# A change to a kernel

A Trainium2 kernel in Tile. Each change is traced through the code before it is run; then its result is given, and at the end why.

## The inputs

From the reference program:

~~~python
kernel_name = 'mk_adj_preln_d1_adj_768_0c56ca'
def setup_inputs(seed: int = 0):
    np.random.seed(seed)
    _w = jnp.asarray
    def _rec_inputs():
        import jax
        import jax.numpy as jnp
        _gk = jax.random.key(seed)
        x = -0.0001538 + 1 * jax.random.normal(jax.random.fold_in(_gk, 1), (128, 128, 768), jnp.float32)
        _a = jax.random.bernoulli(jax.random.fold_in(_gk, 2), 0.125, (128, 128, 128))
        _af = _a.astype(jnp.float32)
        _af = _af * jax.random.uniform(jax.random.fold_in(_gk, 3), (128, 128, 128), jnp.float32, 0.05, 0.999992)
        adj = _af
        return x, adj
    x, adj = _rec_inputs()
    def _L0_gnn_setup():
        import jax, jax.numpy as jnp
        import numpy as np
        B, N, D, H = (8, 1024, 768, 12)
        HD = D // H
        def _split_heads(x):
            b, n, _ = x.shape
            return x.reshape(b, n, H, HD).transpose(0, 2, 1, 3)
        key = jax.random.key(seed)
        ks = jax.random.split(key, 10)
        input_graph = jax.random.normal(ks[0], (B, N, D), dtype=jnp.float32)
        u = jax.random.uniform(ks[1], (B, N, N), dtype=jnp.float32)
        keep = jax.random.uniform(ks[2], (B, N, N)) < 0.15
        adj = jnp.where(keep, u, 0.0)
        s = 1.0 / np.sqrt(D)
        Wq = jax.random.normal(ks[3], (D, D), dtype=jnp.float32) * s
        bq = jnp.zeros((D,), dtype=jnp.float32)
        Wk = jax.random.normal(ks[4], (D, D), dtype=jnp.float32) * s
        bk = jnp.zeros((D,), dtype=jnp.float32)
        Wv = jax.random.normal(ks[5], (D, D), dtype=jnp.float32) * s
        bv = jnp.zeros((D,), dtype=jnp.float32)
        beta = jnp.asarray(0.1, dtype=jnp.float32)
        return {'input_graph': input_graph, 'adj': adj, 'Wq': Wq, 'bq': bq, 'Wk': Wk, 'bk': bk, 'Wv': Wv, 'bv': bv, 'beta': beta}
    _L0_gnn_all = _L0_gnn_setup()
    _L0_gnn_in = {k: v for k, v in _L0_gnn_all.items() if k in ('Wq', 'bq', 'Wk', 'bk', 'Wv', 'bv', 'beta', )}
    del _L0_gnn_all
    return {
        "x": x,
        "adj": adj,
        "L0_gnn_Wq": _L0_gnn_in["Wq"],
        "L0_gnn_bq": _L0_gnn_in["bq"],
        "L0_gnn_Wk": _L0_gnn_in["Wk"],
        "L0_gnn_bk": _L0_gnn_in["bk"],
        "L0_gnn_Wv": _L0_gnn_in["Wv"],
        "L0_gnn_bv": _L0_gnn_in["bv"],
        "L0_gnn_beta": _L0_gnn_in["beta"],
    }
~~~

## The kernel

This version passes the check below. Parts that the changes do not touch are left out, as marked.

~~~python
import math
from collections import deque
from contextlib import ExitStack
import concourse.bass as bass
import concourse.tile as tile
from concourse import mybir
from concourse.masks import make_identity
from concourse._compat import with_exitstack
F32 = mybir.dt.float32
I32 = mybir.dt.int32
U8 = mybir.dt.uint8
AF = mybir.ActivationFunctionType
ALU = mybir.AluOpType
AX = mybir.AxisListType
P = 128
HEADS = 12
GRP = 4
EPS = 1e-5
MASKED = -9000000000000000.0
SCORE_CAP = 60.0
BIAS_CAP = 20.0
SUM_CAP = 1e15
TINY = 1e-30
# ... lines 24 to 37 left out
):
    nc = tc.nc
    keep = ctx.enter_context(tc.tile_pool(name="keep", bufs=1))
    bad = keep.tile([1, 1], I32, name="bad")
# ... lines 42 to 46 left out
PRODUCTS = (
# ... lines 48 to 63 left out
SUMS_A = (
# ... lines 65 to 68 left out
SUMS_B = (
# ... lines 70 to 76 left out
PREPARED = (
# ... lines 78 to 82 left out
SC_AT = 1
WARM = 13
ZORDER = (1, 0, 3, 5, 2, 7, 10, 6, 11, 13, 4, 9, 14, 8, 12)
QORDER = (4, 0, 1, 8, 2, 3, 5, 6, 7, 10, 9, 11, 13, 12, 14)
LORDER = (1, 4, 0, 8, 5, 2, 10, 3, 6, 7, 13, 9, 11, 12, 14)
ORDER = {"qk0": ZORDER, "v": ZORDER, "qk1": QORDER}
RING = 5
RESIDENT = (3, 7, 10, 14, 18, 22, 25, 29, 33, 37, 40, 44)
SPOT = ("S7", "S0", "S5", "S14", "S11", "S6", "S1", "S9", "S10", "S2")
LAG = {("v", 8): 4, ("v", 12): 5}
ZONES = (5, 1, 2, 3, 4, 0, 6)
LEFT = (6, 2, 1, 4, 3, 5, 0)
RIGHT = (3, 4, 2, 0, 1, 5, 6)
@with_exitstack
def direct(ctx, tc, x, adj, wq, bq, wk, bk, wv, bv, beta, out, bad):
    nc = tc.nc
    B, N, D = x.shape
    HD = D // HEADS
    NC = D // P
    NG = B // GRP
    W = GRP * N
    H2 = W // 2
    VH = D // 2
    VE = HD + 1
    ISCALE = math.sqrt(HD)
    SQ = 32
    NB = P // SQ
    QD = D // NB
    assert N == P and 2 * HD == P and B % GRP == 0 and W == 512 and NC == 6 and GRP == 4
    const = ctx.enter_context(tc.tile_pool(name="const", bufs=1))
    work = ctx.enter_context(tc.tile_pool(name="work", bufs=4))
    stat = ctx.enter_context(tc.tile_pool(name="stat", bufs=4))
    dram = ctx.enter_context(tc.tile_pool(name="dram", bufs=1, space=bass.MemoryType.DRAM))
    psum = ctx.enter_context(tc.tile_pool(name="psum", bufs=1, space=bass.MemoryType.PSUM))
    pairs = deque(psum.tile([P, 2, W], F32, name=f"pair{i}") for i in range(4))
    take, give = pairs.popleft, pairs.append
    xg, xp, A, full, wide, biasT, vt, qk = {}, {}, {}, {}, {}, {}, {}, {}
    RAW = NC * 6 * P
    sbig = const.tile([P, 2 * RAW + 2 * D + 2 * P], F32, name="sbig")
    def flat(lo, hi):
        return sbig[:, lo:hi]
    def block(i):
        return flat(7 * P * i, 7 * P * (i + 1)).rearrange("p (z n) -> p z n", n=P)
    spare = 7 * P * (len(SPOT) + 1)
    half_homes = [flat(spare + i * D // 2, spare + (i + 1) * D // 2) for i in range(2)]
    def home_x(G, r):
        if (G, r) in ((0, 0), (1, 1)):
            t = flat(2 * RAW, 2 * RAW + 2 * D).rearrange("p (m f) -> p m f", f=QD)
        else:
            t = work.tile([P, 2 * NB, QD], F32, tag="x", name=f"x_{G}_{r}", bufs=1)
        xp[G, r] = t
        for g in range(2):
            xg[G, 2 * r + g] = t[:, g * NB:(g + 1) * NB, :]
        return t
    def load_x(G, r):
        home_x(G, r)
        src = x[G * GRP + 2 * r:G * GRP + 2 * r + 2].rearrange("g (b i) (a f) -> a i (g b) f", i=SQ, a=NB)
        for a in range(NB):
            nc.sync.dma_start(xp[G, r][a * SQ:(a + 1) * SQ], src[a])
    home_x(0, 0)
    for g in range(2):
        t = xg[0, g]
        for h, engine in enumerate((nc.sync, nc.scalar)):
            rows = slice(h * HD, (h + 1) * HD)
            engine.dma_start(t[rows].rearrange("p b f -> p (b f)"), x[g, rows])
    spot = 2 * RAW + 2 * D
    ident = flat(spot, spot + P)
    make_identity(nc, ident)
    mean8 = flat(spot + P, spot + 2 * P).rearrange("p (a i) -> p a i", i=SQ)
    nhalf = const.tile([P, 1], F32, name="nhalf")
    nc.gpsimd.memset(nhalf, -0.5)
    ones = const.tile([P, 1], F32, name="ones")
    nc.gpsimd.memset(ones, 1.0)
    masked = const.tile([P, 1], F32, name="masked")
    nc.gpsimd.memset(masked, MASKED)
    beta_s = const.tile([P, 1], F32, name="beta_s")
    NS = 2 * NG + 1
    seen = const.tile([P, NS], F32, name="seen")
    over = const.tile([P, NS + 24], F32, name="over")
    nc.gpsimd.memset(seen, 0.0)
    vring = [const.tile([P, 2 * GRP, VE], F32, name=f"v{i}") for i in range(6)]
    nv = [0]
    wt = {}
    rows_of = {}
    for name, w in (("q", wq), ("k", wk), ("v", wv)):
        rows_of[name] = w.rearrange("(a c j) n -> a j c n", a=NB, j=SQ)
    def load_cols(engine, t, name, at, chunks=slice(0, NC)):
        for a in range(NB):
            engine.dma_start(t[a * SQ:(a + 1) * SQ], rows_of[name][a][:, chunks, at:at + t.shape[-1]])
    def raw_qk(u, t, parts, engines=(nc.sync, nc.sync)):
        v = t.rearrange("p (c i j n) -> p c i j n", c=NC, i=2, j=3)
        for lo, hi in parts:
            for i, name in enumerate(("q", "k")):
                load_cols(engines[i], v[:, :, i, lo:hi].rearrange("p c j n -> p c (j n)"), name, (lo + 3 * u) * P)
        for k in range(3):
            for j in range(3):
                wt[f"qk{u}", f"B{k}{j}"] = v[:, 2 * k:2 * k + 2, :, j]
    def raw_v():
        t = flat(RAW, RAW + NC * 4 * P).rearrange("p (c n) -> p c n", c=NC)
        own = flat(RAW + NC * 4 * P, 2 * RAW).rearrange("p (c n) -> p c n", c=NC)
        load_cols(nc.sync, t, "v", 0)
        load_cols(nc.sync, own, "v", 4 * P)
        for k in range(3):
            for j in range(3):
                b = t[:, :, j * 2 * P:(j + 1) * 2 * P] if j < 2 else own
                wt["v", f"B{k}{j}"] = b[:, 2 * k:2 * k + 2].rearrange("p c (i n) -> p c i n", i=2)
    sequence = [(sl, n) for sl in ("qk0", "v", "qk1") for n in ORDER[sl]]
    resident = {key: const.tile([P, 7, P], F32, name=f"res_{key[0]}_{key[1]}") for key in (sequence[at] for at in RESIDENT)}
    kept, tz = {}, {}
    def quarters(t):
        return t[:, 0:6].rearrange("p (c z) n -> p c z n", c=2)[:, :, 0:2]
    def prepare(sl):
        def home(name):
            n = [i for i, p in enumerate(PRODUCTS) if p[1] == name][0]
            if (sl, n) in resident:
                return resident[sl, n]
            return work.tile([P, 7, P], F32, tag="T", name=f"prep_{sl}_{n}", bufs=RING)
        def rest(n, t, b11, b12, b22):
            nc.vector.tensor_tensor(t[:, 6], b12, b11, ALU.subtract)
            nc.vector.tensor_tensor(t[:, 2], b22, b12, ALU.add)
            nc.gpsimd.tensor_tensor(t[:, 4], t[:, 1], t[:, 6], ALU.add)
            nc.gpsimd.tensor_tensor(t[:, 5], t[:, 0], t[:, 4], ALU.subtract)
            if (sl, n) not in resident:
                k = kept[sl, n] = dram.tile([P, 7, P], F32, name=f"kept_{sl}_{n}")
                nc.sync.dma_start(k, t)
        made = {}
        def sums(name):
            for out, a, b, sign in SUMS_B:
                if out == name:
                    if out not in made:
                        made[out] = home(out)
                    at = [quarters(made[q]) if q in made else wt[sl, q] for q in (a.strip("-"), b)]
                    op = ALU.add if sign > 0 else ALU.subtract
                    if a[0] == "-":
                        nc.vector.scalar_tensor_tensor(quarters(made[out]), at[0], -1.0, at[1], op0=ALU.mult, op1=op)
                    else:
                        nc.vector.tensor_tensor(quarters(made[out]), at[0], at[1], op)
        def finish(name):
            n = [i for i, p in enumerate(PRODUCTS) if p[1] == name][0]
            if name in made:
                t = made[name]
                rest(n, t, t[:, 3], t[:, 4], t[:, 1])
            else:
                t, b = home(name), wt[sl, name]
                for z, c, i in ((3, 1, 0), (0, 0, 0), (1, 0, 1)):
                    nc.scalar.copy(t[:, z], b[:, c, i])
                rest(n, t, b[:, 1, 0], b[:, 1, 1], b[:, 0, 1])
        steps = []
        for first, then_finish in PREPARED:
            for name in first:
                steps.append(lambda name=name: sums(name))
            for name in then_finish:
                steps.append(lambda name=name: finish(name))
        return steps
    def order_of(G, sl):
        return LORDER if G == NG - 1 and sl == "qk1" else ORDER[sl]
# ... lines 239 to 241 left out
    def load_T():
        if nt[0] < len(ring):
            G, sl, n = ring[nt[0]]
            nt[0] += 1
            t = tz[G, sl, n] = work.tile([P, 7, P], F32, tag="T", name=f"T_{G}_{sl}_{n}", bufs=RING)
            nc.sync.dma_start(t, kept[sl, n])
# ... lines 248 to 251 left out
    tables = const.tile([P, 1], F32, name="tables")
    loaded = nc.scalar.activation(tables, nhalf, AF.Relu)
    beta_c = const.tile([P, 1], F32, name="beta_c")
    nc.scalar.dma_start(beta_c, beta[None, :].to_broadcast([P, 1]))
    bqk = const.tile([P, 3, NC], F32, name="bqk")
    bqk_rows = work.tile([2 * NC, P], F32, tag="xo", name="bqk_rows", bufs=3)
    nc.scalar.dma_start(bqk_rows[0:NC], bq.rearrange("(c p) -> c p", p=P))
    nc.scalar.dma_start(bqk_rows[NC:2 * NC], bk.rearrange("(c p) -> c p", p=P))
    bv_b = const.tile([P, D], F32, name="bv_b")
    st, pm, rstd, shift = {}, {}, {}, {}
    def stats(G, g):
        if G not in st:
            st[G] = work.tile([P, GRP * NB, nc.vector.BN_STATS_DIM], F32, tag="xo", name=f"st_{G}", bufs=3)
        for b in range(NB):
            nc.vector.bn_stats(st[G][:, g * NB + b, :], xg[G, g][:, b, :])
    def halves(G, lo, hi, n):
        return st[G].rearrange("p b (h m) -> p b h m", h=2)[:, lo:hi, :, n]
    def moments_1(G, lo, hi):
        n = hi - lo
        bank = pm[G, lo, "bank"] = take()
        pm[G, lo] = bank[:, 0, 0:4 * n].rearrange("p (s b h) -> p s b h", s=2, h=2)
        for q in range(0, P, HD):
            nc.tensor.matmul(pm[G, lo][q:q + HD, 0], mean8.rearrange("p a i -> p (a i)")[:, q:q + HD],
                             halves(G, lo, hi, 1), start=True, stop=True)
        mean = stat.tile([P, n], F32, tag="mean", name=f"mean_{G}_{lo}", bufs=1)
        nc.vector.tensor_reduce(mean, pm[G, lo][:, 0], AX.X, ALU.add)
        d = stat.tile([P, n, 2], F32, tag="dev", name=f"dev_{G}_{lo}", bufs=1)
        nc.vector.tensor_tensor(d, halves(G, lo, hi, 1), mean[:, :, None].to_broadcast([P, n, 2]), ALU.add)
        nc.vector.tensor_tensor(d, d, d, ALU.mult)
        nc.vector.scalar_tensor_tensor(d, halves(G, lo, hi, 2), 2.0 / QD, d, op0=ALU.mult, op1=ALU.add)
        return mean, d
    def moments_2(G, lo, hi, mean, d):
        n = hi - lo
        for q in range(0, P, HD):
            nc.tensor.matmul(pm[G, lo][q:q + HD, 1], mean8.rearrange("p a i -> p (a i)")[:, q:q + HD], d,
                             start=True, stop=True)
        ve = stat.tile([P, n], F32, tag="ve", name=f"ve_{G}_{lo}", bufs=1)
        nc.vector.tensor_reduce(ve, pm[G, lo][:, 1], AX.X, ALU.add)
        give(pm[G, lo, "bank"])
        nc.vector.tensor_scalar(ve, ve, -1.0, EPS, op0=ALU.mult, op1=ALU.add)
        r = stat.tile([P, n], F32, tag="rstd", name=f"rstd_{G}_{lo}", bufs=1)
        nc.gpsimd.tensor_tensor(r, ve, nhalf.to_broadcast([P, n]), ALU.pow)
        t = stat.tile([P, n], F32, tag="shift", name=f"shift_{G}_{lo}", bufs=1)
        shifted = nc.gpsimd.tensor_tensor(t, mean, r, ALU.mult)
        for b in range(lo, hi):
            rstd[G, b], shift[G, b] = r[:, b - lo:b - lo + 1], t[:, b - lo:b - lo + 1]
        return shifted
    rows = {}
    def load_half(G, n):
        g, h = n // 2, n % 2
        if G == 2 or n % 3 == 2:
            t = work.tile([P, VH], F32, tag="adj", name=f"half_{G}_{g}_{h}", bufs=1)
        else:
            t = half_homes[n % 3]
        rows[G, g, h] = t
        nc.sync.dma_start(t, x[G * GRP + g, :, h * VH:(h + 1) * VH])
    def half_stats(G, n):
        g, h = n // 2, n % 2
        if n == 0:
            rows[G] = stat.tile([P, GRP, 2, nc.vector.BN_STATS_DIM], F32, tag="strow", name=f"strow_{G}", bufs=1)
            rows[G, "mv"] = stat.tile([P, GRP, nc.vector.BN_AGGR_DIM], F32, tag="mvrow", name=f"mvrow_{G}", bufs=1)
        nc.vector.bn_stats(rows[G][:, g, h, :], rows.pop((G, g, h)))
        if h:
            nc.vector.bn_aggr(rows[G, "mv"][:, g, :], rows[G][:, g])
    def row_moments(G):
        mv = rows[G, "mv"]
        ve = stat.tile([P, GRP], F32, tag="verow", name=f"verow_{G}", bufs=1)
        nc.vector.tensor_scalar(ve, mv[:, :, 1], EPS, None, op0=ALU.add)
        mean = stat.tile([P, GRP], F32, tag="meanrow", name=f"meanrow_{G}", bufs=1)
        nc.vector.tensor_scalar(mean, mv[:, :, 0], -1.0, None, op0=ALU.mult)
        t = stat.tile([P, 2, GRP], F32, tag="row2", name=f"row2_{G}", bufs=1)
        nc.gpsimd.tensor_tensor(t[:, 0], ve, nhalf.to_broadcast([P, GRP]), ALU.pow)
        nc.gpsimd.tensor_tensor(t[:, 1], mean, t[:, 0], ALU.mult)
        to = stat.tile([P, NB, 2, GRP], F32, tag="block2", name=f"block2_{G}", bufs=1)
        turned = dram.tile([SQ, NB, 2 * GRP], F32, name=f"turned_{G}")
        later(lambda: nc.sync.dma_start(turned.rearrange("i b s -> b i s"), t.rearrange("p s g -> p (s g)")), 5)
        later(lambda: nc.sync.dma_start(to.rearrange("p b s g -> p (b s g)"),
                                        turned.rearrange("i b s -> i (b s)")[None].to_broadcast([NB, SQ, NB * 2 * GRP])), 8)
        for g in range(GRP):
            for b in range(NB):
                rstd[G, g * NB + b], shift[G, g * NB + b] = to[:, b, 0, g:g + 1], to[:, b, 1, g:g + 1]
    def norm(G, g, lo=0, hi=NB):
        for b in range(lo, hi):
            t = xg[G, g][:, b, :]
            n = g * NB + b
            nc.scalar.activation(t, t, AF.Relu, bias=shift[G, n], scale=rstd[G, n])
    def home_A(G, name):
        t = wide[G, name] = work.tile([P, 2 * GRP, P], F32, tag=name, name=f"{name}_{G}", bufs=1 + (name[1] == "0"))
        full[G, name] = t[:, 0:7]
        A[G, name] = t[:, GRP:2 * GRP].rearrange("p (c g) n -> p c (g n)", c=2)
        return A[G, name]
    def to_hT(G, r, k):
        t = home_A(G, f"A{r}{k}")
        src = xp[G, r].rearrange("p m (c j) -> p c m j", c=NC)[:, 2 * k:2 * k + 2]
        return nc.vector.transpose(t.rearrange("p c (m i) -> p c m i", i=SQ), src)
    def sum_acts(G, name):
        _, a, b, sign = [row for row in SUMS_A if row[0] == name][0]
        t = full[G, name] = block(SPOT.index(name))
        nc.vector.tensor_tensor(t, full[G, a], full[G, b], ALU.add if sign > 0 else ALU.subtract)
    def inner(G, name):
        t = wide[G, name]
        e = nc.gpsimd
        e.tensor_tensor(t[:, 0:2], t[:, 7:8].to_broadcast([P, 2, P]), t[:, 5:7], ALU.subtract)
        e.tensor_tensor(t[:, 2], t[:, 6], t[:, 0], ALU.subtract)
        e.tensor_tensor(t[:, 3], t[:, 4], t[:, 2], ALU.subtract)
    def load_adj(G):
        t = work.tile([P, GRP, NB, SQ], F32, tag="adj", name=f"adj_{G}", bufs=1)
        src = adj[G * GRP:(G + 1) * GRP].rearrange("g (b i) (a j) -> a i (g b) j", i=SQ, a=NB)
        for a in range(NB):
            nc.sync.dma_start(t[a * SQ:(a + 1) * SQ].rearrange("p g b j -> p (g b) j"), src[a])
        return t
    turned = {}
    def bias_steps(G):
        raw = turned.pop((G, "raw")).rearrange("p g b j -> p g (b j)")
        t = biasT[G] = work.tile([P, GRP, N], F32, tag="biasT", name=f"biasT_{G}", bufs=2)
        nc.vector.transpose(t, raw)
        nc.scalar.activation(raw, raw, AF.Square, scale=beta_s)
        yield
        nc.vector.tensor_reduce(seen[:, NG + G:NG + G + 1], raw.rearrange("p g n -> p (g n)"), AX.X, ALU.max)
        yield
        nc.vector.tensor_scalar(raw, t, 0.0, 0.0, op0=ALU.is_gt, op1=ALU.is_equal)
        nc.vector.tensor_scalar(t, t, beta_c, BIAS_CAP * ISCALE, op0=ALU.mult, op1=ALU.min)
        yield
        nc.vector.copy_predicated(t, raw.bitcast(I32), masked[:, :, None].to_broadcast([P, GRP, N]))
    banks = {}
    between, deferred, weighing, trailing = deque(), deque(), deque(), deque()
    def later(f, slots=1):
        while len(deferred) < slots:
            deferred.append([])
        deferred[slots - 1].append(f)
    def overdue():
        if deferred:
            for f in deferred.popleft():
                f()
    def turn():
        while between and next(between[0], None) is None:
            between.popleft()
    homes = deque(const.tile([P, 7, P], F32, name=f"home{i}") for i in range(6))
    home_of = {}
    def home_qk(G, sl, r, j, zones=False):
        t = home_of[G, sl, r, j] = homes.popleft()
        return t if zones else t[:, 0:4].rearrange("p (i g) n -> p i (g n)", i=2)
    def leave(*key):
        homes.append(home_of.pop(key))
    def side(G, u, r, j, i, g):
        t = qk[G, f"qk{u}", r, j]
        if t.shape[1] == 2:
            return t[:, i, g * N:(g + 1) * N]
        return t[:, (3, 4, 0, 6)[2 * g + i], :]
    left = {}
    def product_z(G, sl, n):
        an, bn, chain, uses = PRODUCTS[n]
        mine = [i for i in order_of(G, sl) if PRODUCTS[i][2] == chain]
        first = n == mine[0]
# ... lines 406 to 411 left out
        for at, z in enumerate(ZONES):
# ... lines 413 to 422 left out
        for (r, j), sign in uses:
            key = (G, sl, r, j)
            op = ALU.add if sign > 0 else ALU.subtract
            if key not in qk:
                left[key] = sum(k == (r, j) for q in PRODUCTS for k, _ in q[3])
                t = qk[key] = home_qk(*key, zones=True)
                if sl == "v":
                    bias = bv_b[:, j * 2 * P:(j + 1) * 2 * P].rearrange("p (i n) -> p i n", i=2)
                    nc.scalar.activation(t[:, 0:5], p[:, 0:5], AF.Copy, scale=float(sign))
                    nc.vector.tensor_tensor(t[:, 5:7], bias, p[:, 5:7], op)
                else:
                    oc = j + 3 * int(sl[2])
                    nc.scalar.activation(t[:, 0:5], p[:, 0:5], AF.Copy, scale=float(sign))
                    for at, of in ((5, 0), (6, 2)):
                        nc.scalar.activation(t[:, at], p[:, at], AF.Identity, bias=bqk[:, of, oc:oc + 1],
                                             scale=float(sign))
            else:
                t = qk[key]
                nc.vector.tensor_tensor(t, t, p[:, 0:7], op)
            left[key] -= 1
# ... lines 443 to 447 left out
    def decode(G, sl, r, j, e=nc.gpsimd):
        t = qk[G, sl, r, j]
        def twice(z):
            return t[:, z:z + 1].to_broadcast([P, 2, P])
# ... lines 452 to 459 left out
        def heads(z):
            return t[:, z].rearrange("p (h d) -> p h d", d=HD)
# ... lines 462 to 470 left out
    def load_xo(G, oc):
        t = xo[G, oc] = work.tile([P, GRP, P], F32, tag="xo", name=f"xo_{G}_{oc}", bufs=3)
        nc.sync.dma_start(t, x[G * GRP:(G + 1) * GRP, :, oc * P:(oc + 1) * P].rearrange("g n d -> n g d"))
    masking = deque()
    def scores(G, u, j):
# ... lines 476 to 486 left out
        def mask():
            e = es[G, oc] = work.tile([P, 2, W], F32, tag="e", name=f"e_{G}_{oc}", bufs=3)
            bias = biasT[G].rearrange("p g n -> p (g n)")[:, None].to_broadcast([P, 2, W])
            nc.vector.scalar_tensor_tensor(e, ps, SCORE_CAP * ISCALE, bias, op0=ALU.min, op1=ALU.add)
            give(ps)
            trailing.append(lambda: nc.scalar.activation(e, e, AF.Exp, scale=1.0 / ISCALE))
        masking.append(mask)
    sums, weighed = {}, {}
    def weigh(G, oc, pa, o):
        n = pa.shape[1]
        if G not in sums:
            sums[G] = stat.tile([P, 6, 2, 2, 4], F32, tag="sm", name=f"sm_{G}", bufs=1)
# ... lines 499 to 509 left out
        def divide():
            for r in range(n):
                for b in range(4):
                    nc.scalar.activation(o[:, r, b, 0:HD], pa[:, r, b, 0:HD], AF.Copy, scale=t[:, 1, r, b:b + 1])
        return divide
    def attend(G, oc, behind=4):
        between.append(attend_steps(G, oc, behind))
# ... lines 517 to 533 left out
        def leave_pair():
            nc.scalar.copy(o.rearrange("p r b e -> p r (b e)"), pair[:, :, 0:4 * VE])
            give(pair)
            later(lambda: trailing.append(weigh(G, oc, o, o)), 2)
        weighing.append(leave_pair)
        def add():
            nc.vector.tensor_tensor(t, t.rearrange("p g (i d) -> p g i d", i=2),
                                    o[:, :, :, 0:HD].rearrange("p r (g i) d -> p (r g) i d", i=2), ALU.add)
        def send():
            nc.sync.dma_start(out[G * GRP:(G + 1) * GRP, :, oc * P:(oc + 1) * P].rearrange("g n d -> n g d"), t)
# ... lines 544 to 547 left out
    def scores_half(G, oc, r):
        u, j = oc // 3, oc % 3
        g0 = G * GRP + 2 * r
        t = xo[G, oc, r] = work.tile([P, 2, P], F32, tag="xo", name=f"xo_{G}_{oc}_{r}", bufs=3)
# ... lines 552 to 560 left out
        e = es[G, oc, r] = work.tile([P, 2, 2, N], F32, tag="e", name=f"e_{G}_{oc}_{r}", bufs=3)
        bias = biasT[G][:, 2 * r:2 * r + 2, :].rearrange("p g n -> p (g n)")[:, None].to_broadcast([P, 2, H2])
# ... lines 563 to 565 left out
        nc.scalar.activation(e2, e2, AF.Exp, scale=1.0 / ISCALE)
    def attend_half(G, oc, r, late):
        if "o" not in left:
            left["o"] = work.tile([P, 2 * NB, QD], F32, tag="x", name="o_last", bufs=1).rearrange("p m f -> p (m f)")
            left["at"] = 0
        o = left["o"][:, left["at"]:left["at"] + 2 * P].rearrange("p (b d) -> p b d", d=HD)
        left["at"] += 2 * P
        bank = take()
        pa = bank[:, 0, 0:4 * VE].rearrange("p (b e) -> p b e", e=VE)
        for i in range(2):
            for g in range(2):
                h = 2 * oc + i
                for q in range(0, P, HD):
                    nc.tensor.matmul(pa[q:q + HD, 2 * g + i, :], es[G, oc, r][:, i, g, q:q + HD],
                                     vt[G, "v", r, h // 4][:, 4 * g + h % 4, :], start=True, stop=True)
        t = xo[G, oc, r]
        g0 = G * GRP + 2 * r
        def send():
            nc.sync.dma_start(out[g0:g0 + 2, :, oc * P:(oc + 1) * P].rearrange("g n d -> n g d"), t)
        if not late:
            weigh(G, oc, pa[:, None], o[:, None])()
            give(bank)
            nc.vector.tensor_add(t, t, o.rearrange("p (b j) d -> p b (j d)", j=2))
            send()
            return
        at = NS + 8 * (oc - 3)
        m = stat.tile([P, 2, 4], F32, tag="smhalf", name=f"sm_{G}_{oc}_{r}", bufs=3)
        nc.vector.tensor_scalar(m[:, 0], pa[:, :, HD], TINY, None, op0=ALU.max)
        nc.vector.reciprocal(m[:, 1], m[:, 0])
        for b in range(2):
            nc.scalar.activation(o[:, b], pa[:, b, 0:HD], AF.Copy, scale=m[:, 1, b:b + 1])
        nc.vector.tensor_scalar(over[:, at:at + 4], pa[:, :, HD], SUM_CAP, None, op0=ALU.is_ge)
        nc.vector.tensor_scalar(over[:, at + 4:at + 8], pa[:, :, HD], 1.0 / SUM_CAP, None, op0=ALU.is_le)
        for b in range(2, 4):
            to = t[:, b // 2, (b % 2) * HD:(b % 2 + 1) * HD]
            nc.vector.scalar_tensor_tensor(to, pa[:, b, 0:HD], m[:, 1, b:b + 1], to, op0=ALU.mult, op1=ALU.add)
        give(bank)
        nc.vector.tensor_add(t[:, 0], t[:, 0], o[:, 0:2].rearrange("p j d -> p (j d)"))
        send()
    def trail():
        while trailing:
            trailing.popleft()()
    def behind_product(at, todo):
        pending = [masking.popleft() for _ in range(len(masking))]
        for f in todo.get(at, ()):
            f()
        for f in pending:
            f()
        while weighing:
            weighing.popleft()()
        overdue()
    def run(products, todo):
        for at, steps in enumerate(products):
            next(steps)
            behind_product(at, todo)
            next(steps)
            trail()
            for f in todo.get((at, "post"), ()):
                f()
    def slice_z(G, sl, todo):
        run([product_z(G, sl, n) for n in order_of(G, sl)], todo)
    def plain_slice(G, sl, todo, rows=(0, 1)):
        n = 0
        row0 = None
        for r in rows:
            for j in range(3):
                row0 = last if (r, j) == (1, 0) and sl == "qk0" else row0
                bank = take()
                p = bank[:, :, 0:H2]
                parts = (slice(0, N), slice(N, H2)) if sl == "qk0" and r == j == 0 else (slice(0, H2),)
                for at, k in [(at, k) for at in parts for k in range(3)]:
                    a, b = A[G, f"A{r}{k}"], wt[sl, f"B{k}{j}"]
                    for i in range(2):
                        for c in range(2):
                            lhs, rhs = b[:, c, i], a[:, c, at]
                            if sl == "v":
                                lhs, rhs = a[:, c, i * N:(i + 1) * N], b[:, c].rearrange("p i n -> p (i n)")
                            for q in range(0, P, HD) if sl == "qk1" else (slice(0, P),):
                                q = slice(q, q + HD) if sl == "qk1" else q
                                with ExitStack() as behind:
                                    if sl == "qk0" and r == 1:
                                        behind.enter_context(tc.issue_after(row0.ins))
                                    last = nc.tensor.matmul(p[q, i, at], lhs[:, q], rhs, start=(k == 0 and c == 0),
                                                            stop=(c == 1), skip_group_check=True)
                            turn()
                    if at is not parts[-1]:
                        if k == 2:
                            with tc.issue_after(last.ins):
                                second()
                        continue
                    if k == 2:
                        if sl == "v":
                            t = vt[G, sl, r, j] = vring[nv[0] % len(vring)]
                            nv[0] += 1
                            bias = bv_b[:, j * 2 * P:(j + 1) * 2 * P].rearrange("p (h d) -> p h d", d=HD)
                            nc.vector.tensor_tensor(
                                t.rearrange("p (g h) e -> p g h e", g=2)[:, :, :, 0:HD],
                                bias[:, None, :, :].to_broadcast([P, 2, 4, HD]),
                                p.rearrange("p g (h d) -> p g h d", d=HD), ALU.add)
                        else:
                            t = qk[G, sl, r, j] = home_qk(G, sl, r, j)
                            oc = j + 3 * int(sl[2])
                            for i in range(2):
                                nc.scalar.activation(t[:, i, :], p[:, i, :], AF.Identity, bias=bqk[:, i, oc:oc + 1])
                        give(bank)
                    behind_product(n, todo)
                    trail()
                    for f in todo.get((n, "post"), ()):
                        f()
                    n += 1
# ... lines 676 to 678 left out
    first = {}
    def rows_1(g, h):
        t = xg[0, g].rearrange("p b f -> p (b f)")
        if not h:
            first["st", g] = stat.tile([P, 2, nc.vector.BN_STATS_DIM], F32, tag="strow_0", name=f"strow0_{g}", bufs=2)
# ... lines 684 to 690 left out
        mv = stat.tile([P, nc.vector.BN_AGGR_DIM], F32, tag="mvrow_0", name=f"mvrow0_{g}", bufs=2)
        nc.vector.bn_aggr(mv, s)
        ve = stat.tile([P, 1], F32, tag="verow_0", name=f"verow0_{g}", bufs=2)
        first["ve"] = nc.vector.tensor_scalar(ve, mv[:, 1:2], EPS, None, op0=ALU.add)
        r = stat.tile([P, 1], F32, tag="rsrow", name=f"rsrow_{g}", bufs=2)
        nc.gpsimd.tensor_tensor(r, ve, nhalf, ALU.pow)
        return mv, r
    def rows_2(g, mv, r):
        v = xg[0, g].rearrange("p b (c j) -> p c b j", c=NC)
        for k in range(3):
            if not k:
                first["rows", g] = work.tile([P, 3, 2, P], F32, tag="e", name=f"rows_{g}", bufs=3)
# ... lines 703 to 722 left out
    def second():
# ... lines 724 to 731 left out
        fold = work.tile([P, SQ], F32, tag="xo", name="fold", bufs=3)
# ... lines 733 to 737 left out
    def half(step):
        if step == 0:
            for g in range(2, GRP):
                stats(0, g)
        elif step == 1:
            first["got"] = moments_1(0, 2 * NB, 4 * NB)
        else:
            first["pool"] = moments_2(0, 2 * NB, 4 * NB, *first["got"])
            for g in range(2, GRP):
                norm(0, g)
            for k in range(3):
                first["dve"] = to_hT(0, 1, k)
    def behind_rows(f, *args):
        with tc.issue_after(first["dve"].ins):
            return f(*args)
    def after(f, *args):
        with tc.issue_after(first["dve"].ins), tc.issue_after(first["pool"].ins):
            return f(*args)
    def halve_bias():
        b = bv_b.rearrange("p (j i n) -> p j i n", j=3, i=2)
        nc.gpsimd.tensor_tensor(b[:, :, 1], b[:, :, 1], b[:, :, 0], ALU.subtract)
    def add_raw(G):
        turned[G, "raw"] = load_adj(G)
    todo, steps, mom = {}, {}, []
    def then(at, f, *args):
        todo.setdefault(at, []).append(lambda: f(*args))
    def bias(G, *at):
        def go():
            if G not in steps:
                steps[G] = bias_steps(G)
            next(steps[G], None)
        for n in at:
            then(n, go)
    def attention(G, u, at):
        for n, j in at:
            then(n - 3, load_xo, G, 3 * u + j)
            then((n, "post"), attend, G, 3 * u + j, 5)
    def at_slots(f, G, slots):
        for at, names in slots:
            for name in names:
                then(at, f, G, *((int(name[1]), int(name[2])) if f is to_hT else (name,)))
    def turn_act(G, slots):
        for at, name in slots:
            then(at, to_hT, G, int(name[1]), int(name[2]))
            then(at, inner, G, name)
    def sums_at(G, slots):
        for at, name in slots:
            then(at, sum_acts, G, name)
    prep = deque(prepare("qk0") + prepare("v"))
    def step(count):
        for _ in range(count):
            if prep:
                prep.popleft()()
# ... lines 791 to 801 left out
    for g in range(GRP):
        then(g, stats, 1, g)
        then(12 + g, norm, 1, g)
    then(5, lambda: raw_qk(1, flat(0, RAW), ((0, 3),)))
    then(5, lambda: prep.extend(prepare("qk1")))
    then(8, lambda: mom.extend(moments_1(1, 0, GRP * NB)))
    then(10, lambda: moments_2(1, 0, GRP * NB, *mom))
    for n in range(18):
        then(n, step, 2 - (n < 4))
    bias(0, 8, 9, 11, 13)
    then((14, "post"), add_raw, 1)
    plain_slice(0, "v", todo)
    todo.clear()
    for n, j in ((1, 0), (2, 1), (3, 2)):
        then((n, "post"), scores, 0, 0, j)
    attention(0, 0, ((11, 2), (13, 1), (15, 0)))
    for n in range(14):
        then(n, step, 2)
    then(1, halve_bias)
    turn_act(1, ((2, "A01"), (3, "A02"), (4, "A00"), (9, "A10"), (10, "A11"), (11, "A12")))
    sums_at(1, ((12, "S1"), (13, "S9"), (14, "S10"), (15, "S2")))
    then(12, homes.append, block(len(SPOT)))
    bias(1, 4, 5, 6, 7)
    for n, at in enumerate((8, 10, 12, 14, 16)):
        then((at, "post"), load_half, 2, n)
    for n, at in enumerate((10, 12, 14, 16)):
        then(at, half_stats, 2, n)
# ... lines 829 to 831 left out
    for G in range(1, NG):
# ... lines 833 to 835 left out
        then(3, scores, G - 1, 1, 0)
        then((5, "post"), scores, G - 1, 1, 1)
        attention(G - 1, 1, ((7, 2), (10, 0), (12, 1)))
        if G == 1:
            sums_at(1, ((0, "S6"), (1, "S7"), (2, "S0"), (5, "S5"), (7, "S14"), (9, "S11")))
            then((0, "post"), load_x, 2, 0)
            for n, at in enumerate((0, 2, 4, 6)):
                then(at, half_stats, 2, 4 + n)
                if n:
                    then((at - 2, "post"), load_half, 2, 4 + n)
            then(7, row_moments, 2)
        else:
            sums_at(G, ((0, "S7"), (1, "S0"), (4, "S5"), (7, "S14"), (9, "S11")))
            if more:
                for g in range(2):
                    for h in range(2):
                        then((2 * g + h, "post"), norm, G + 1, g, 2 * h, 2 * h + 2)
                turn_act(G + 1, ((5, "A01"), (6, "A00"), (11, "A02")))
                then((12, "post"), load_x, G + 1, 1)
        slice_z(G, "qk0", todo)
        todo.clear()
# ... lines 857 to 859 left out
        if more:
            then((11, "post"), add_raw, G + 1)
            for g in range(2):
                for h in range(2):
                    then((2 * g + h, "post"), norm, G + 1, g + (G > 1) * 2, 2 * h, 2 * h + 2)
            if G == 1:
                turn_act(2, ((5, "A01"), (6, "A00"), (7, "A02"), (14, "A11")))
                then((8, "post"), load_x, 2, 1)
                for g in range(2, GRP):
                    then((10 + g, "post"), norm, 2, g)
            else:
                turn_act(G + 1, ((6, "A11"),))
            if G + 2 < NG:
                for n, at in enumerate((0, 0, 0, 3, 5, 6, 8, 9)):
                    then((at, "post"), load_half, G + 2, n)
                for n, at in enumerate((3, 5, 6, 8, 9, 11, 12, 13)):
                    then(at, half_stats, G + 2, n)
        slice_z(G, "v", todo)
        todo.clear()
        if not more:
            break
        attention(G, 0, ((3, 2), (7, 1), (10, 0)))
        turn_act(G + 1, ((1, "A10"), (4, "A12")))
        sums_at(G + 1, ((6, "S1"), (7, "S9"), (8, "S2"), (9, "S6"), (10, "S10")))
        bias(G + 1, 0, 2, 4, 5)
        if G + 2 < NG:
            then(5, row_moments, G + 2)
            then((6, "post"), load_x, G + 2, 0)
        slice_z(G, "qk1", todo)
    for at, f, *args in (
# ... lines 890 to 898 left out
    scores_half(G, 4, 1)
    attend_half(G, 4, 0, False)
    nc.vector.tensor_scalar(over[:, 0:NS], seen, SUM_CAP, None, op0=ALU.is_ge)
    attend_half(G, 3, 0, True)
    attend_half(G, 4, 1, True)
    pf = take()
    nc.tensor.matmul(pf[0:1, 0, 0:NS + 24], ones, over, start=True, stop=True)
    nc.vector.tensor_reduce(bad, pf[0:1, 0, 0:NS + 24], AX.X, ALU.max)
    ordered.close()
@with_exitstack
def general(ctx, tc, x, adj, wq, bq, wk, bk, wv, bv, beta, out):
    nc = tc.nc
    B, N, D = x.shape
    HD = D // HEADS
    NC = D // P
    VH = D // 2
    SCALE = 1.0 / math.sqrt(HD)
    const = ctx.enter_context(tc.tile_pool(name="gconst", bufs=1))
    work = ctx.enter_context(tc.tile_pool(name="gwork", bufs=2))
    psum = ctx.enter_context(tc.tile_pool(name="gpsum", bufs=1, space=bass.MemoryType.PSUM))
    ident = const.tile([P, P], F32, name="g_ident")
    make_identity(nc, ident)
    nhalf = const.tile([P, 1], F32, name="g_nhalf")
    nc.gpsimd.memset(nhalf, -0.5)
    beta_c = const.tile([P, 1], F32, name="g_beta")
    nc.sync.dma_start(beta_c, beta[None, :].to_broadcast([P, 1]))
    with tc.For_i(0, D, P) as at:
        cols = bass.ds(at, P)
        w_sb = {}
        for name, src in (("wq", wq), ("wk", wk), ("wv", wv)):
            w_sb[name] = work.tile([P, NC, P], F32, tag=name, name=f"g_{name}", bufs=1)
            nc.sync.dma_start(w_sb[name], src[:, cols].rearrange("(c p) d -> p c d", p=P))
        bq_c = work.tile([P, 1], F32, tag="bq", name="g_bq", bufs=1)
        bk_c = work.tile([P, 1], F32, tag="bk", name="g_bk", bufs=1)
        bv_b = work.tile([P, P], F32, tag="bv", name="g_bv", bufs=1)
# ... lines 934 to 936 left out
        with tc.For_i(0, B, 1) as b:
            one = bass.ds(b, 1)
            xg = work.tile([P, D], F32, tag="x", name="g_x")
            nc.sync.dma_start(xg, x[one].rearrange("b n d -> (b n) d"))
            a = work.tile([P, N], F32, tag="a", name="g_a")
            nc.sync.dma_start(a, adj[one].rearrange("b q k -> (b q) k"))
            o = work.tile([P, P], F32, tag="o", name="g_o")
            nc.sync.dma_start(o, x[one, :, cols].rearrange("b n d -> (b n) d"))
            bias = work.tile([P, N], F32, tag="bias", name="g_bias")
            nc.vector.tensor_scalar(bias, a, beta_c, None, op0=ALU.mult)
            kp = work.tile([P, N], U8, tag="kp", name="g_kp")
            nc.vector.tensor_scalar(kp, a, 0.0, None, op0=ALU.is_gt)
            st = work.tile([P, 2, nc.vector.BN_STATS_DIM], F32, tag="st", name="g_st")
            for s in range(2):
                nc.vector.bn_stats(st[:, s, :], xg[:, s * VH:(s + 1) * VH])
            mv = work.tile([P, nc.vector.BN_AGGR_DIM], F32, tag="mv", name="g_mv")
            nc.vector.bn_aggr(mv, st)
            ve = work.tile([P, 1], F32, tag="ve", name="g_ve")
            nc.vector.tensor_scalar(ve, mv[:, 1:2], EPS, None, op0=ALU.add)
            rstd = work.tile([P, 1], F32, tag="rstd", name="g_rstd")
            nc.gpsimd.tensor_tensor(rstd, ve, nhalf, ALU.pow)
            xn = work.tile([P, D], F32, tag="xn", name="g_xn")
            nc.vector.tensor_scalar(xn, xg, mv[:, 0:1], rstd, op0=ALU.subtract, op1=ALU.mult)
            hT = work.tile([P, NC, N], F32, tag="hT", name="g_hT")
            for c in range(NC):
                pt = psum.tile([P, N], F32, tag="pt", name=f"g_pt{c}")
                nc.tensor.transpose(pt, xn[:, c * P:(c + 1) * P], ident)
                nc.scalar.activation(hT[:, c, :], pt, AF.Relu)
            pv = psum.tile([P, P], F32, tag="pv", name="g_pv")
            pq = psum.tile([P, N], F32, tag="pq", name="g_pq")
            pk = psum.tile([P, N], F32, tag="pk", name="g_pk")
# ... lines 968 to 972 left out
            v = work.tile([P, P], F32, tag="v", name="g_v")
            nc.vector.tensor_add(v, pv, bv_b)
            qT = work.tile([P, N], F32, tag="q", name="g_q")
            kT = work.tile([P, N], F32, tag="k", name="g_k")
            nc.vector.tensor_scalar(qT, pq, bq_c, SCALE, op0=ALU.add, op1=ALU.mult)
            nc.scalar.activation(kT, pk, AF.Identity, bias=bk_c)
            for j in range(2):
                r = slice(j * HD, (j + 1) * HD)
                sc = psum.tile([P, N], F32, tag="sc", name=f"g_sc{j}")
                nc.tensor.matmul(sc, qT[r, :], kT[r, :], start=True, stop=True)
                t = work.tile([P, N], F32, tag="t", name=f"g_t{j}")
# ... lines 984 to 986 left out
                nmax = work.tile([P, 1], F32, tag="nmax", name=f"g_nmax{j}")
                nc.vector.tensor_reduce(nmax, t, AX.X, ALU.max, negate=True)
                sm = work.tile([P, 1], F32, tag="sm", name=f"g_sm{j}")
                nc.scalar.activation(t, t, AF.Exp, bias=nmax, accum_out=sm)
                rs = work.tile([P, 1], F32, tag="rs", name=f"g_rs{j}")
                nc.vector.reciprocal(rs, sm)
                pp = psum.tile([P, N], F32, tag="pp", name=f"g_pp{j}")
                nc.tensor.transpose(pp, t, ident)
                pT = work.tile([P, N], F32, tag="pT", name=f"g_pT{j}")
                nc.scalar.copy(pT, pp)
                pa = psum.tile([P, HD], F32, tag="pa", name=f"g_pa{j}")
# ... lines 998 to 1000 left out
_INS = ['x', 'adj', 'L0_gnn_Wq', 'L0_gnn_bq', 'L0_gnn_Wk', 'L0_gnn_bk', 'L0_gnn_Wv', 'L0_gnn_bv', 'L0_gnn_beta']
_OUTS = [((128, 128, 768), 'float32')]
def kernel(**inputs):
# ... lines 1004 to 1010 left out
    for name in _INS:
# ... lines 1012 to 1014 left out
        args.append(nc.dram_tensor(f"in_{name}_dram", a.shape, _mybir.dt.from_np(a.dtype), kind="ExternalInput").ap())
    for i, (shape, dtype) in enumerate(_OUTS):
        dt = _mybir.dt.from_np(_np.dtype(dtype))
        args.append(nc.dram_tensor(f"out_{i}_dram", shape, dt, kind="ExternalOutput").ap())
# ... lines 1019 to 1024 left out
~~~

## The check

Each version is built for the chip and then run in the instruction-level simulator with its race detector on. The run must end, and the outputs must be finite and agree with the reference within bounds. A version can fail by a data race, a semaphore race, a deadlock, NaN or inf, wrong values, a read of memory that it has not written, or a refusal by the build. The simulator fills memory that was never written with NaN and refuses most reads of bytes that still belong to an earlier tile. Tile gives a tile its slot at its first write; tiles of one tag take their slots in the order in which the code first writes them, while other ready work may be reordered; a deadlock over slots is found when the kernel is built.

## Change 1, to the kernel above

~~~diff
--- before.py
+++ after.py
@@ -151,7 +151,7 @@
     mean8 = flat(spot + P, spot + 2 * P).rearrange("p (a i) -> p a i", i=SQ)
     nhalf = const.tile([P, 1], F32, name="nhalf")
     nc.gpsimd.memset(nhalf, -0.5)
-    ones = const.tile([P, 1], F32, name="ones")
+    ones = const.tile([P, P], F32, name="ones")
     nc.gpsimd.memset(ones, 1.0)
     masked = const.tile([P, 1], F32, name="masked")
     nc.gpsimd.memset(masked, MASKED)
@@ -169,14 +169,22 @@
     def load_cols(engine, t, name, at, chunks=slice(0, NC)):
         for a in range(NB):
             engine.dma_start(t[a * SQ:(a + 1) * SQ], rows_of[name][a][:, chunks, at:at + t.shape[-1]])
+    def name_raw(u, v):
+        for k in range(3):
+            for j in range(3):
+                wt[f"qk{u}", f"B{k}{j}"] = v[:, 2 * k:2 * k + 2, :, j]
     def raw_qk(u, t, parts, engines=(nc.sync, nc.sync)):
         v = t.rearrange("p (c i j n) -> p c i j n", c=NC, i=2, j=3)
         for lo, hi in parts:
             for i, name in enumerate(("q", "k")):
                 load_cols(engines[i], v[:, :, i, lo:hi].rearrange("p c j n -> p c (j n)"), name, (lo + 3 * u) * P)
-        for k in range(3):
-            for j in range(3):
-                wt[f"qk{u}", f"B{k}{j}"] = v[:, 2 * k:2 * k + 2, :, j]
+        name_raw(u, v)
+    def raw_qk1_piece(at):
+        v = flat(0, RAW).rearrange("p (c i n) -> p c i n", c=NC, i=2)
+        a, i = at // 2, at % 2
+        nc.sync.dma_start(v[a * SQ:(a + 1) * SQ, :, i], rows_of[("q", "k")[i]][a][:, :, 3 * P:6 * P])
+        if not at:
+            name_raw(1, flat(0, RAW).rearrange("p (c i j n) -> p c i j n", c=NC, i=2, j=3))
     def raw_v():
         t = flat(RAW, RAW + NC * 4 * P).rearrange("p (c n) -> p c n", c=NC)
         own = flat(RAW + NC * 4 * P, 2 * RAW).rearrange("p (c n) -> p c n", c=NC)
@@ -299,7 +307,7 @@
     rows = {}
     def load_half(G, n):
         g, h = n // 2, n % 2
-        if G == 2 or n % 3 == 2:
+        if n % 3 == 2:
             t = work.tile([P, VH], F32, tag="adj", name=f"half_{G}_{g}_{h}", bufs=1)
         else:
             t = half_homes[n % 3]
@@ -313,7 +321,7 @@
         nc.vector.bn_stats(rows[G][:, g, h, :], rows.pop((G, g, h)))
         if h:
             nc.vector.bn_aggr(rows[G, "mv"][:, g, :], rows[G][:, g])
-    def row_moments(G):
+    def row_moments(G, first=5, then=8):
         mv = rows[G, "mv"]
         ve = stat.tile([P, GRP], F32, tag="verow", name=f"verow_{G}", bufs=1)
         nc.vector.tensor_scalar(ve, mv[:, :, 1], EPS, None, op0=ALU.add)
@@ -324,9 +332,9 @@
         nc.gpsimd.tensor_tensor(t[:, 1], mean, t[:, 0], ALU.mult)
         to = stat.tile([P, NB, 2, GRP], F32, tag="block2", name=f"block2_{G}", bufs=1)
         turned = dram.tile([SQ, NB, 2 * GRP], F32, name=f"turned_{G}")
-        later(lambda: nc.sync.dma_start(turned.rearrange("i b s -> b i s"), t.rearrange("p s g -> p (s g)")), 5)
+        later(lambda: nc.sync.dma_start(turned.rearrange("i b s -> b i s"), t.rearrange("p s g -> p (s g)")), first)
         later(lambda: nc.sync.dma_start(to.rearrange("p b s g -> p (b s g)"),
-                                        turned.rearrange("i b s -> i (b s)")[None].to_broadcast([NB, SQ, NB * 2 * GRP])), 8)
+                                        turned.rearrange("i b s -> i (b s)")[None].to_broadcast([NB, SQ, NB * 2 * GRP])), then)
         for g in range(GRP):
             for b in range(NB):
                 rstd[G, g * NB + b], shift[G, g * NB + b] = to[:, b, 0, g:g + 1], to[:, b, 1, g:g + 1]
@@ -365,7 +373,7 @@
         raw = turned.pop((G, "raw")).rearrange("p g b j -> p g (b j)")
         t = biasT[G] = work.tile([P, GRP, N], F32, tag="biasT", name=f"biasT_{G}", bufs=2)
         nc.vector.transpose(t, raw)
-        nc.scalar.activation(raw, raw, AF.Square, scale=beta_s)
+        trailing.append(lambda: nc.scalar.activation(raw, raw, AF.Square, scale=beta_s))
         yield
         nc.vector.tensor_reduce(seen[:, NG + G:NG + G + 1], raw.rearrange("p g n -> p (g n)"), AX.X, ALU.max)
         yield
@@ -428,8 +436,8 @@
                 t = qk[key] = home_qk(*key, zones=True)
                 if sl == "v":
                     bias = bv_b[:, j * 2 * P:(j + 1) * 2 * P].rearrange("p (i n) -> p i n", i=2)
+                    nc.vector.tensor_tensor(t[:, 5:7], bias, p[:, 5:7], op)
                     nc.scalar.activation(t[:, 0:5], p[:, 0:5], AF.Copy, scale=float(sign))
-                    nc.vector.tensor_tensor(t[:, 5:7], bias, p[:, 5:7], op)
                 else:
                     oc = j + 3 * int(sl[2])
                     nc.scalar.activation(t[:, 0:5], p[:, 0:5], AF.Copy, scale=float(sign))
@@ -648,6 +656,10 @@
                                     last = nc.tensor.matmul(p[q, i, at], lhs[:, q], rhs, start=(k == 0 and c == 0),
                                                             stop=(c == 1), skip_group_check=True)
                             turn()
+                    if sl == "v" and k == 0:
+                        for i in range(2):
+                            nc.tensor.matmul(p[:, i], ones[0:1], bv_b[0:1, j * 2 * P:(j + 1) * 2 * P], start=False,
+                                             stop=True, skip_group_check=True)
                     if at is not parts[-1]:
                         if k == 2:
                             with tc.issue_after(last.ins):
@@ -657,11 +669,8 @@
                         if sl == "v":
                             t = vt[G, sl, r, j] = vring[nv[0] % len(vring)]
                             nv[0] += 1
-                            bias = bv_b[:, j * 2 * P:(j + 1) * 2 * P].rearrange("p (h d) -> p h d", d=HD)
-                            nc.vector.tensor_tensor(
-                                t.rearrange("p (g h) e -> p g h e", g=2)[:, :, :, 0:HD],
-                                bias[:, None, :, :].to_broadcast([P, 2, 4, HD]),
-                                p.rearrange("p g (h d) -> p g h d", d=HD), ALU.add)
+                            nc.scalar.copy(t.rearrange("p (g h) e -> p g h e", g=2)[:, :, :, 0:HD],
+                                           p.rearrange("p g (h d) -> p g h d", d=HD))
                         else:
                             t = qk[G, sl, r, j] = home_qk(G, sl, r, j)
                             oc = j + 3 * int(sl[2])
@@ -801,11 +810,12 @@
     todo.clear()
     for g in range(GRP):
         then(g, stats, 1, g)
-        then(12 + g, norm, 1, g)
-    then(5, lambda: raw_qk(1, flat(0, RAW), ((0, 3),)))
+        then(13 + g, norm, 1, g)
+    for n in range(8):
+        then(5 + n, raw_qk1_piece, n)
     then(5, lambda: prep.extend(prepare("qk1")))
-    then(8, lambda: mom.extend(moments_1(1, 0, GRP * NB)))
-    then(10, lambda: moments_2(1, 0, GRP * NB, *mom))
+    then(9, lambda: mom.extend(moments_1(1, 0, GRP * NB)))
+    then(12, lambda: moments_2(1, 0, GRP * NB, *mom))
     for n in range(18):
         then(n, step, 2 - (n < 4))
     bias(0, 8, 9, 11, 13)
@@ -818,14 +828,10 @@
     for n in range(14):
         then(n, step, 2)
     then(1, halve_bias)
-    turn_act(1, ((2, "A01"), (3, "A02"), (4, "A00"), (9, "A10"), (10, "A11"), (11, "A12")))
+    turn_act(1, ((3, "A01"), (4, "A02"), (5, "A00"), (9, "A10"), (10, "A11"), (11, "A12")))
     sums_at(1, ((12, "S1"), (13, "S9"), (14, "S10"), (15, "S2")))
     then(12, homes.append, block(len(SPOT)))
     bias(1, 4, 5, 6, 7)
-    for n, at in enumerate((8, 10, 12, 14, 16)):
-        then((at, "post"), load_half, 2, n)
-    for n, at in enumerate((10, 12, 14, 16)):
-        then(at, half_stats, 2, n)
     for n in range(RING):
         then(10 + n, load_T)
     plain_slice(0, "qk1", todo, (1, 0))
@@ -839,11 +845,11 @@
         if G == 1:
             sums_at(1, ((0, "S6"), (1, "S7"), (2, "S0"), (5, "S5"), (7, "S14"), (9, "S11")))
             then((0, "post"), load_x, 2, 0)
-            for n, at in enumerate((0, 2, 4, 6)):
-                then(at, half_stats, 2, 4 + n)
-                if n:
-                    then((at - 2, "post"), load_half, 2, 4 + n)
-            then(7, row_moments, 2)
+            for n, at in enumerate((0, 0, 0, 3, 4, 5, 6, 7)):
+                then((at, "post"), load_half, 2, n)
+            for n, at in enumerate((3, 4, 5, 6, 7, 8, 9, 10)):
+                then(at, half_stats, 2, n)
+            then(10, row_moments, 2, 3, 5)
         else:
             sums_at(G, ((0, "S7"), (1, "S0"), (4, "S5"), (7, "S14"), (9, "S11")))
             if more:
@@ -859,16 +865,17 @@
         then(7, scores, G, 0, 0)
         if more:
             then((11, "post"), add_raw, G + 1)
-            for g in range(2):
-                for h in range(2):
-                    then((2 * g + h, "post"), norm, G + 1, g + (G > 1) * 2, 2 * h, 2 * h + 2)
             if G == 1:
+                for g in range(2):
+                    then((2 + g, "post"), norm, 2, g)
                 turn_act(2, ((5, "A01"), (6, "A00"), (7, "A02"), (14, "A11")))
                 then((8, "post"), load_x, 2, 1)
                 for g in range(2, GRP):
                     then((10 + g, "post"), norm, 2, g)
             else:
-                turn_act(G + 1, ((6, "A11"),))
+                for n, at in enumerate((5, 6, 8, 9)):
+                    then((at, "post"), norm, G + 1, 2 + n // 2, n % 2 * 2, n % 2 * 2 + 2)
+                turn_act(G + 1, ((12, "A11"),))
             if G + 2 < NG:
                 for n, at in enumerate((0, 0, 0, 3, 5, 6, 8, 9)):
                     then((at, "post"), load_half, G + 2, n)
@@ -878,7 +885,7 @@
         todo.clear()
         if not more:
             break
-        attention(G, 0, ((3, 2), (7, 1), (10, 0)))
+        attention(G, 0, ((3, 2), (8, 1), (11, 0)))
         turn_act(G + 1, ((1, "A10"), (4, "A12")))
         sums_at(G + 1, ((6, "S1"), (7, "S9"), (8, "S2"), (9, "S6"), (10, "S10")))
         bias(G + 1, 0, 2, 4, 5)
@@ -902,7 +909,7 @@
     attend_half(G, 3, 0, True)
     attend_half(G, 4, 1, True)
     pf = take()
-    nc.tensor.matmul(pf[0:1, 0, 0:NS + 24], ones, over, start=True, stop=True)
+    nc.tensor.matmul(pf[0:1, 0, 0:NS + 24], ones[:, 0:1], over, start=True, stop=True)
     nc.vector.tensor_reduce(bad, pf[0:1, 0, 0:NS + 24], AX.X, ALU.max)
     ordered.close()
 @with_exitstack
~~~

### Trace

1. Hunks in order.
- `ones` grows from [P,1] to [P,P].
- `name_raw` is split out of `raw_qk`. `raw_qk1_piece(at)` does one of 8 DMAs into `flat(0, RAW)`.
- `load_half`: G==2 now uses `half_homes` for n%3 in {0,1}.
- `row_moments` takes its two delays as arguments.
- `bias_steps`: Square goes through `trailing`.
- `product_z` "v": two PSUM readers swapped.
- `plain_slice` "v": a K=1 bias matmul is added at k==0, and evacuation becomes `nc.scalar.copy`.
- Slots move: raw pieces 5..12, moments 9 and 12, norm(1) 13..16, `turn_act(1)`, the G=2 half loads and stats, norms in "v", and attention (8,1),(11,0).
- The final matmul uses `ones[:, 0:1]`.

2. Bias matmul. For sl == "v" `parts` has one slice(0,256). `bank` is [P,2,512] fp32, so `p[:, 0]` and `p[:, 1]` lie in two different 2 KiB banks. For k=0, i=0: c=0 has start=True, c=1 accumulates; i=1 does the same in its own bank. Then comes `ones[0:1]` [1,128] against `bv_b[0:1, j*256:(j+1)*256]` [1,256], start=False. The Trainium skill says a matmul without first_mm adds where the bit is set, and the k=0 matmuls have set it on all 256 columns. k=1 and k=2 have start=False, so the bias is added exactly once. Partition 0 with K=1 is a legal start, and 256 columns fit a bank. stop=True midway has no effect on the chip, and the group check is skipped.

3. Are `bv_b` row 0 and `ones` written by then? The old reader ran at k==2, slot 2; the new one runs before slot 0's todo. Could the load sit in slots 0..2? The "v" todo is printed between `todo.clear()` and `plain_slice(0, "v", todo)`, and none of its entries writes `bv_b`. Its load, in unprinted lines, therefore precedes the slice. `halve_bias` runs at slot 1 of "qk1", later, and changes only `b[:, :, 1]` on GpSimd, after all these reads. `ones` is memset whole.

4. Evacuation: source [P,2,4,64] from p, destination columns 0:HD of each VE=65 row. Shapes match, and column 64 stays as before. ScalarE may read PSUM. `give(bank)` follows the copy. In "v" the layout is out[token, g, 256 cols], and the bias varies by column, which the ones-row product gives.

5. Raw pieces. at=0..7 gives a=0..3, i=0..1. The view "p (c i n)" has n=384, equal to (j n) in the old view. The source is `[:, :, 384:768]`, shape [32,6,384] on both sides. All four partition blocks and both i are covered. The danger: `name_raw` runs at slot 5, while the last piece is written at slot 12. Could a "qk1" prepare step read old bytes? `prep` is a FIFO: qk0, v, then qk1. Counting steps in the slice: slots 0..3 give 4, slots 4..11 give 16, so 20 before slot 12; in slot 12 the piece is registered ahead of `step`.

6. Let K be steps per slice and S the unprinted steps run during "qk0". The hazard needs S+20 > 2K. The old code overwrote `flat(0, RAW)` at slot 5, after 6 steps, so the reads of qk0 raw data were nearly done by then: about K <= S+6. K is at least 15 finishes plus at least 6 sums (nine raw B blocks cannot serve 15 products with distinct names), so K>=21. All preparation must end within 60 further steps, so 3K <= S+60. For K=21 the hazard needs S>22; for K=25 it needs S>30, well beyond the 19 that the reuse at slot 5 asks for. PREPARED and the early steps are left out, so this is likely safe, not proven. The direct reader, the "qk1" slice, is after slot 17.

7. moments(1): `take()` at 9 and `give` at 12, with one pair for the slice; four pairs exist. `st_1` in tag "xo" stays live until moments_1 at 9; no xo tile is loaded in the "v" slice. norm(1,g) runs at 13..16, after moments_2 at 12, and A01 is turned at slot 3 of "qk1". Tag "x" is next written at G=1. Order holds.

8. Halves of G=2. `half_homes` are flat(9856,10240) and flat(10240,10624), inside the home of xp(1,1), flat(9216,10752). Is x(1,1) dead? Its last readers are A10, A11, A12 at slots 9, 10, 11 of "qk1"; the first half load is now at slot 0 post of G=1's qk0. The old loads at slot 8 post would have clashed, hence the old special case. Reuse: n=3 loads at 3 post after stats 0 at slot 3; n=4 at 4 after stats 1; n=6 at 6 after stats 3; n=7 at 7 after stats 4. Tag "adj": n=2 is read at 5, n=5 loads at 5 post, stats 5 at 8; adj_2 comes in "v" 11 post. bias(1) ended with adj_1 at slot 7 of "qk1". No slot cycle appears.

9. row_moments(2) at slot 10 is registered after half_stats 7 at 10. `overdue()` in the same slot pops the first list, so delay 3 runs at slot 12 and delay 5 at 14, the last slot of the slice. The DRAM write precedes its read. norm(2,0) runs at (2,"post") of "v", later. block2_3 is written in "qk1", after norm(2,3) at 11 post. The parameters `first` and `then` shadow outer names only there.

10. Norms for G>1: g=2,3 halves at 5,6,8,9 post, A11 at 12, A10 and A12 in qk1. `load_x(G+1,1)` was at qk0 12 post. All halves are done before slot 12.

11. Square: `trailing` is drained by `trail()` in the same slot, after the transpose of `raw`. The reduce comes on the next call; bias slots (8,9,11,13), (4,5,6,7), (0,2,4,5) are distinct. The Square is thus always traced between them.

12. The swap in product_z: zones 0:5 and 5:7 share the second bank, and Tile serialises same-bank engines. The values are independent.

13. Attention (8,1),(11,0): xo loads at 5 and 8; the next xo load is slot 4 of the next slice. Three xo slots suffice. e tiles of the next slice need releases of oc2 and oc1 first, both earlier. attend_steps is left out, so pair use cannot be counted, but spacing 3 already existed.

14. Space, printed tiles in bytes per partition: sbig 44032, resident 43008, homes 21504, T 17920, x 6144, vring 12480, xo 6144, e 12288, adj 2048, biasT 4096, nine A buffers 36864, bv_b 3072, bqk 96: 209696. Small constants 896, stat tags 1632: 212224. The limit is about 212,800 (about 208 KiB). `ones` adds 480: 212704, about 100 left. An attend output of 2080 bytes in its own tag would already overflow the passing version, so it has no tag of its own; in xo it would add 96, leaving almost none. Unprinted small tiles could use this up; nothing shown does.

15. Weighing: no certain fault. The riskiest new access is the `wt["qk1", ...]` read against pieces landing up to slot 12, closed by the FIFO order of `prep` and the count in step 6; next is the 480-byte growth, which fits by the printed sum. The bias matmul is sound through `start=(k == 0 and c == 0)`. The forecast is a pass, with residual risk in space and in the unseen step count.

Verdict before the run: it passes the check (chance of passing: 80 in 100).

### Result

The version passed the check. It also gave the right result on a Trainium2 chip.

## Why change 1 passed

A near version read memory that it had not written, or went out of bounds:

~~~text
RuntimeError: Attempt to read data for sbuf tensor home3_155 (id: 41) accessed memory that's partially uninitialized
~~~

From that version to this one (the hunks that bear on the fault; 16 others are left out):

~~~diff
--- before.py
+++ after.py
@@ -429,6 +437,6 @@
                 if sl == "v":
                     bias = bv_b[:, j * 2 * P:(j + 1) * 2 * P].rearrange("p (i n) -> p i n", i=2)
-                    nc.scalar.activation(t[:, 0:4], p[:, 0:4], AF.Copy, scale=float(sign))
                     nc.vector.tensor_tensor(t[:, 5:7], bias, p[:, 5:7], op)
+                    nc.scalar.activation(t[:, 0:5], p[:, 0:5], AF.Copy, scale=float(sign))
                 else:
                     oc = j + 3 * int(sl[2])
~~~

The narrowest place is the first use of a tile in `product_z` for `sl == "v"`. `home_qk(*key, zones=True)` hands out a [P, 7, P] home, and two writes must fill it. Here `nc.vector.tensor_tensor(t[:, 5:7], bias, p[:, 5:7], op)` fills zones 5 and 6, and `nc.scalar.activation(t[:, 0:5], p[:, 0:5], ...)` fills zones 0 to 4. Together they cover all seven, and their destinations are disjoint, so swapping them changes no value.

The near version copied `t[:, 0:4]` from `p[:, 0:4]` and so left zone 4 unwritten. A later product on the same key runs `nc.vector.tensor_tensor(t, t, p[:, 0:7], op)`, which reads all seven zones. The plain slices of G = 0 fill only `t[:, 0:4]` of a home, so zone 4 of a home could still be unwritten when "v" first took it. The message names `home3_155` as partially uninitialized, which fits. That the accumulate is the reader is likely, since the message names no instruction.

The rule comes from the checker's message and the code: every zone must be written before a whole-tile read. The added bias matmul holds too: `start=(k == 0 and c == 0)` sets the bits first, so its `start=False` adds, as the Trainium skill states for matmuls without `first_mm`.

The trace in hindsight. The forecast was right. Steps 2 to 4 and 8 carried it by closing the bias matmul and the new half homes. Step 12 came to the decisive line but tested only order and bank sharing. It did not count that 0:5 and 5:7 fill seven zones.

Step 9 is false: "after norm(2,3) at 11 post". `then((10 + g, "post"), norm, 2, g)` puts g = 3 at 13 post; the order against "qk1" still holds.

Step 6 rested on the left-out PREPARED and early step counts, step 12 on the left-out view `p`, step 13 on the left-out `attend_steps`, and step 14 guessed the tag of the attend output. The pass settles for this build that space suffices and that no slot deadlock arises. The right result on the chip supports the preparation order.

To carry over. When a change splits or reorders the first writes of a reused multi-zone tile between two engines, add up the written index ranges and compare them with the range that the next whole-tile read takes.
